# A change to a kernel

A Trainium2 kernel in Tile for eight cores. Each change is traced through the code before it is run; then its result is given, and at the end why.

## The inputs

From the reference program:

~~~python
kernel_name = 'mk_adaln_d1_jaxref_r8_db7c1e'
~~~

The reference program's inputs, by name, type and shape, before any split over the cores:

~~~text
L0_attn_x: bfloat16 [16, 256, 128]
L0_attn_Wqkv: bfloat16 [128, 384]
L0_attn_bqkv: bfloat16 [384]
L0_attn_Wln: bfloat16 [128, 128]
L0_attn_bln: bfloat16 [128]
L0_ffn_Wqkv: bfloat16 [6, 128, 3072]
L0_ffn_q_scale: bfloat16 [6, 64]
L0_ffn_k_scale: bfloat16 [6, 64]
L0_ffn_Wo: bfloat16 [6, 1024, 128]
L0_ffn_ln_g: bfloat16 [6, 128]
L0_ffn_ln_b: bfloat16 [6, 128]
L0_ffn_W1: bfloat16 [6, 128, 682]
L0_ffn_b1: bfloat16 [6, 682]
L0_ffn_W2: bfloat16 [6, 341, 128]
L0_ffn_b2: bfloat16 [6, 128]
L0_c: bfloat16 [16, 128]
L0_wmod: bfloat16 [128, 768]
~~~

## The kernel

This version passes the check below. Parts that the changes do not touch are left out, as marked.

~~~python
import math
import ml_dtypes
import numpy as np
import concourse.bass as bass
import concourse.tile as tile
from concourse import mybir
BF = mybir.dt.bfloat16
F32 = mybir.dt.float32
I32 = mybir.dt.int32
ACT = mybir.ActivationFunctionType
OP = mybir.AluOpType
AX = mybir.AxisListType
DEPTH = 6
# ... lines 14 to 19 left out
def _rot_tables():
    half = np.arange(0, 64, 2, dtype=np.float64)
    inv = 1.0 / 10000.0 ** (half / 64)
# ... lines 23 to 38 left out
def _consts():
# ... lines 40 to 45 left out
    one = np.ones((128, 1))
# ... lines 47 to 64 left out
def schedule(ops, slots, preopen=(), lag=0.0, stats=None, hold=0.0, beta=0.0):
# ... lines 66 to 72 left out
    for o in ops:
        for d in o["deps"]:
            users[d].append(o["i"])
# ... lines 76 to 86 left out
    while ready or pend:
        best = None
        for i, t in ready.items():
# ... lines 90 to 96 left out
            st = max(t, free_at[e], now)
            if e == "A" and o["table"] and table not in (None, o["table"]):
                st_ = st + SWITCH
            else:
                st_ = st
            key = (st_ + beta * prio[i], prio[i])
            if best is None or key < best[0]:
                best = (key, i, st, st_)
        nxt = min(pend)[0] if pend else None
        if best is None or (nxt is not None and nxt <= best[3]):
# ... lines 107 to 112 left out
            for u in users[i]:
                same = ops[u]["e"] == ops[i]["e"]
                arrive[u] = max(arrive[u], f + (SAME[ops[i]["e"]] if same else LAT) + (2000 if ops[i]["e"] == "S" else 0))
# ... lines 116 to 119 left out
        _, i, st, st_ = best
# ... lines 121 to 125 left out
        if e == "A" and o["table"]:
# ... lines 127 to 132 left out
        pend.append((f, i))
        order.append((st_, len(order), i))
# ... lines 135 to 137 left out
def kernel(tc, ins, outs):
    nc = tc.nc
    out = outs[0]
    V, A, G, T, S = nc.vector, nc.scalar, nc.gpsimd, nc.tensor, nc.sync
# ... lines 142 to 144 left out
    with ExitStack() as es:
        P = lambda name, bufs, **k: es.enter_context(tc.tile_pool(name=name, bufs=bufs, **k))
        one = P("one", 1)
        wts = P("wts", 2)
        dbl = P("dbl", 2)
        sml = P("sml", 4)
        psW = P("psW", 3, space=bass.MemoryType.PSUM)
        psN = P("psN", 2, space=bass.MemoryType.PSUM)
        def wide(shape):
            return psW.tile(shape, F32, name="wide", tag="wide")
        def pa(shape, dt=F32):
            return psN.tile(shape, dt, name="nar", tag="nar")
        def pt(shape, dt=BF):
            return pa(shape, dt)
        fr_cm = tc.tile_pool(name="front", bufs=1)
        fr = fr_cm.__enter__()
        cst = one.tile([128, cst_d.shape[1]], BF, name="cst")
        S.dma_start(out=cst[:], in_=cst_d[:, :])
        I = cst[:, 0:128]
        NI = cst[:, 128:256]
        CEN = cst[:, 256:384]
        SEL = cst[:, 384:386]
        MEAN = cst[:, 386:387]
        ONE = cst[:, 387:388]
# ... lines 169 to 173 left out
        xt = fr.tile([128, 2, 2, 128], BF, name="xt")
        S.dma_start(out=xt[:], in_=x_in[:, :, :].rearrange("b (p t) f -> p b t f", t=2))
        rowsa = fr.tile([128, 128], BF, name="rowsa")
        V.memset(rowsa[:], 0.0)
        rows = fr.tile([128, 128], BF, name="rows")
# ... lines 179 to 181 left out
        def addrow(key, src, n, w=128, col=0, new=True, eng=None):
# ... lines 183 to 185 left out
            (eng or S).dma_start(out=rows[r0[key] : r0[key] + n, col : col + w], in_=src)
        wmod = fr.tile([128, 768], BF, name="wmod")
        wa = fr.tile([128, 384], BF, name="wa")
        bqk = fr.tile([1, 384], BF, name="bqk")
        wln = fr.tile([128, 128], BF, name="wln")
        A.dma_start(out=rowsa[0:2, :], in_=ins["L0_c"][:, :])
        A.dma_start(out=wmod[:], in_=ins["L0_wmod"][:, :])
        S.dma_start(out=wa[:], in_=ins["L0_attn_Wqkv"][:, :])
        S.dma_start(out=bqk[:], in_=ins["L0_attn_bqkv"][:].unsqueeze(0))
        A.dma_start(out=rowsa[2:5, :], in_=ins["L0_attn_bqkv"][:].rearrange("(a b) -> a b", a=3))
        A.dma_start(out=rowsa[5:6, :], in_=ins["L0_attn_bln"][:].unsqueeze(0))
        S.dma_start(out=wln[:], in_=ins["L0_attn_Wln"][:, :])
        def load_w(l):
            wq = wts.tile([128, 3072], BF, name="wq", tag="wq")
            S.dma_start(out=wq[:], in_=ins["L0_ffn_Wqkv"][l])
            wo = wts.tile([128, 8, 128], BF, name="wo", tag="wo")
            S.dma_start(out=wo[:], in_=ins["L0_ffn_Wo"][l].rearrange("(p r) c -> r p c", r=128))
            w1 = wts.tile([128, 2 * DI], BF, name="w1", tag="w1")
            S.dma_start(out=w1[:], in_=ins["L0_ffn_W1"][l])
            w2 = wts.tile([128, 3, 128], BF, name="w2", tag="w2")
            G.memset(w2[0:1, 2, :], 0.0)
            S.dma_start(out=w2[0:114, 0:2, :], in_=ins["L0_ffn_W2"][l, 0:228].rearrange("(c r) d -> r c d", r=114))
            S.dma_start(out=w2[1:114, 2, :], in_=ins["L0_ffn_W2"][l, 228:341])
# ... lines 209 to 216 left out
            for c, (o, n) in enumerate(CH):
                addrow("b1%d%d" % (half, c), ins["L0_ffn_b1"][:, half * DI + o : half * DI + o + n], DEPTH, n)
        W = {0: load_w(0)}
        rot = one.tile([128, 160, 128], BF, name="rot")
        for i in range(5):
            S.dma_start(out=rot[:, 32 * i : 32 * i + 32, :], in_=rot_d[:, 4096 * i : 4096 * i + 4096].rearrange("p (s c) -> p s c", c=128))
        def rsqrt_steps(ss, n, res, tag):
            d = {}
            def seed0():
                d["y"] = sml.tile([128, n], I32, name="yi", tag="yi" + tag)
                V.tensor_scalar(d["y"][:], ss().bitcast(I32), 1, None, op0=OP.logical_shift_right)
            def seed1():
                V.tensor_scalar(d["y"][:], d["y"][:], -1, 0x5F3759DF, op0=OP.mult, op1=OP.add)
                d["y"] = d["y"][:].bitcast(F32)
            def square():
                d["t"] = sml.tile([128, n], F32, name="t0", tag="t0" + tag)
                V.tensor_tensor(d["t"][:], d["y"], d["y"], op=OP.mult)
            def times():
                V.tensor_tensor(d["t"][:], d["t"][:], ss(), op=OP.mult)
            def poly():
                V.scalar_tensor_tensor(d["t"][:], d["t"][:], -10.0 / 3.0, d["t"][:], op0=OP.add, op1=OP.mult)
            def last():
                V.scalar_tensor_tensor(res(), d["t"][:], 5.0, d["y"], op0=OP.add, op1=OP.mult)
            return [seed0, seed1, square, times, poly, last]
# ... lines 241 to 246 stand in the diff
        V.tensor_copy(pva[:], pa_ps[:, 0:6])
# ... lines 248 to 253 stand in the diff
        V.tensor_copy(s_hi[:], silu[:])
        s_lo = fr.tile([128, 2], BF, name="s_lo")
        V.tensor_tensor(s_lo[:], silu[:], s_hi[:], op=OP.subtract)
        mod_ps = pa([128, 12])
        for j in range(6):
            T.matmul(mod_ps[:, 2 * j : 2 * j + 2], lhsT=wmod[:, 128 * j : 128 * j + 128], rhs=s_hi[:], start=True, stop=False)
            T.matmul(mod_ps[:, 2 * j : 2 * j + 2], lhsT=wmod[:, 128 * j : 128 * j + 128], rhs=s_lo[:], start=False, stop=True)
        mod = one.tile([128, 6, 2], F32, name="mod")
        V.tensor_copy(mod[:].rearrange("p a b -> p (a b)"), mod_ps[:])
        sc1 = one.tile([128, 2, 2], F32, name="sc1")
        for i, j in enumerate((1, 4)):
            V.tensor_scalar(sc1[:, i, :], mod[:, j, :], 1.0, None, op0=OP.add)
        gat = one.tile([128, 2, 2], F32, name="gat")
        sgn = fr.tile([128, 2, 2], F32, name="sgn")
        for i, j in enumerate((2, 5)):
            V.tensor_scalar(sgn[:, i, :], mod[:, j, :], 0.0, 2.0, op0=OP.is_ge, op1=OP.mult)
            V.tensor_scalar(sgn[:, i, :], sgn[:, i, :], -1.0, None, op0=OP.add)
            V.tensor_tensor(gat[:, i, :], mod[:, j, :], sgn[:, i, :], op=OP.mult)
            V.scalar_tensor_tensor(gat[:, i, :], gat[:, i, :], 0.25, sgn[:, i, :], op0=OP.max, op1=OP.mult)
        wm = sml.tile([128, 2], F32, name="wm")
        V.tensor_reduce(wm[:], wa[:, 0:256].rearrange("p (a b) -> p a b", b=128), axis=AX.X, op=OP.add)
        V.tensor_scalar(wm[:], wm[:], 1.0 / 128, None, op0=OP.mult)
        wc = fr.tile([128, 256], BF, name="wc")
        bm = sml.tile([1, 2], F32, name="bm")
        V.tensor_reduce(bm[:, 1:2], bqk[:, 128:256], axis=AX.X, op=OP.add)
        V.tensor_scalar(bm[:, 1:2], bm[:, 1:2], 1.0 / 128, None, op0=OP.mult)
        bc = fr.tile([1, 384], BF, name="bc")
        V.tensor_copy(bc[:, 256:384], bqk[:, 256:384])
        for i in range(2):
            V.tensor_scalar(wc[:, 128 * i : 128 * i + 128], wa[:, 128 * i : 128 * i + 128], wm[:, i : i + 1], None, op0=OP.subtract)
# ... lines 284 to 309 stand in the diff
        V.tensor_scalar(gb[:], gat[:, 0, :], BLN, None, op0=OP.mult)
        perm = lambda t, b: t[:, 256 * b : 256 * b + 256].rearrange("p (c t) -> p t c", t=2)
        for b in range(2):
# ... lines 313 to 403 stand in the diff
        V.tensor_scalar(qsg[:], qsg[:], -1.0, None, op0=OP.add)
        qsc = one.tile([128, 2 * DEPTH], F32, name="qsc")
        V.tensor_tensor(qsc[:], qk_col, qsg[:], op=OP.mult)
        V.scalar_tensor_tensor(qsc[:], qsc[:], 1e-8, qsg[:], op0=OP.max, op1=OP.mult)
        qin = one.tile([128, 2 * DEPTH], F32, name="qin")
        V.tensor_tensor(qin[:], qsc[:], qsc[:], op=OP.mult)
        V.reciprocal(qin[:], qin[:])
        V.tensor_scalar(qin[:], qin[:], 64.0 / 9.0, None, op0=OP.mult)
        gain = one.tile([128, DEPTH], F32, name="gain")
        V.tensor_scalar(gain[:], pv[:, r0["g"] : r0["g"] + DEPTH], 0.375, None, op0=OP.mult)
        sc2 = one.tile([128, 2], F32, name="sc2")
# ... lines 415 to 421 stand in the diff
        vbd = [one.tile([128, 4, 2, 2, 512], BF, name="vbd%d" % b) for b in range(2)]
        khx = one.tile([128, 16, 4, 96], BF, name="khx")
        G.memset(khx[:, :, 0, 0:32], 0.0)
        for b in range(2):
            G.memset(xs[0][b][64:128, 0:1], 0.0)
            G.memset(xb1[b][:, 0:1], 0.0)
            for i in range(2):
                G.memset(vbd[b][64 * i : 64 * i + 64, :, :, 1 - i, :], 0.0)
                G.memset(vbd[b][64 * i : 64 * i + 32, 0, 0, i, :], 0.0)
        def evac(eng, dst, src):
            if eng == "A":
# ... lines 433 to 461 stand in the diff
        def op(eng, ns, fn, r=(), w=(), take=(), give=(), table=None, b=0, kind=None):
            i = len(ops)
            deps = set()
            for k in r:
                deps.update(last_w.get(k, ()))
            for k in w:
                deps.update(readers.get(k, ()))
                deps.update(last_w.get(k, ()))
            for k in r:
                readers.setdefault(k, []).append(i)
            for k in w:
                if readers.get(k):
                    last_w[k] = [i]
                    readers[k] = []
                else:
                    last_w.setdefault(k, []).append(i)
            ops.append(dict(kind=kind, bonus=BONUS.get(kind, 0.0), e=eng, ns=ns, fn=fn, deps=deps, take=take, give=give, table=table, b=b, i=i))
        def pick(kind, default, cost):
            e = CHOICE.get(kind, default)
            return e, cost[e]
        D = {}
        SLOTS = dict(wide=3, nar=2, sq=4, pr=2, pT=2, o=2, ln=2, w=2)
        def act(n, ap=0):
            return 60 + 0.833 * n + 93 * ap
# ... lines 486 to 489 left out
        def project(l, b):
            B = "%d.%d." % (l, b)
            xa = xs[0][b]
            chain = []
            for r, role in enumerate("kq"):
# ... lines 495 to 497 left out
                for hf in range(2):
                    K = B + role + str(hf)
                    hs = slice(4 * hf, 4 * hf + 4)
                    def f1(K=K, wof=wof, hf=hf):
                        ps = D[K] = wide([128, 4, 256])
# ... lines 503 to 505 left out
                    eR, nR = pick("raw%s%d%d" % (role, hf, b), "A", {"A": act(1024, 1), "V": dve(1024)})
                    def f2(K=K, hs=hs, ci=ci, raw=raw, eR=eR):
                        if eR == "A":
                            A.activation(raw[:, hs, :], D[K][:], ACT.Copy, scale=qsc[:, ci : ci + 1])
                        else:
                            V.tensor_scalar(raw[:, hs, :], D[K][:], qsc[:, ci : ci + 1], None, op0=OP.mult)
                    eng, nS = pick("sq%s%d%d" % (role, hf, b), "V", {"V": 600, "G": 2060})
                    def f3(K=K, hs=hs, raw=raw, eng=eng):
                        sq = D[K + "sq"] = tl(sqp, [128, 4, 256], BF, "sq")
                        (G if eng == "G" else V).tensor_tensor(sq[:], raw[:, hs, :], raw[:, hs, :], op=OP.mult)
                    op("T", 4 * 131, f1, [("xs0", b), ("w", l)], [K + "ps"], take=[("wide", K)], b=b, kind="proj%s%d%d" % (role, hf, b))
                    op(eR, nR, f2, [K + "ps"], [("raw", role, hf, b)], give=[("wide", K)], b=b, kind="raw%s%d%d" % (role, hf, b))
                    op(eng, nS, f3, [("raw", role, hf, b)] + chain, [K + "sq"], take=[("sq", K)], b=b, kind="sq%s%d%d" % (role, hf, b))
                    chain = [K + "sq"]
                def f4(ci=ci, B=B, role=role):
                    ss_ps = D[B + "ss" + role] = pa([128, 2, 16])
                    for p in range(8):
                        sq = D[B + role + str(p // 4) + "sq"]
                        for t in range(2):
                            T.matmul(ss_ps[:, t, 2 * p : 2 * p + 2], lhsT=sq[:, p % 4, 128 * t : 128 * t + 128], rhs=sel2[:, ci, :], start=True, stop=True)
                Ks = [B + role + str(hf) for hf in range(2)]
                op("T", 16 * 30, f4, [K + "sq" for K in Ks], [B + "ss" + role], take=[("nar", B + "ss" + role)], give=[("sq", K) for K in Ks], b=b, kind="ss%s%d" % (role, b))
                norm(l, b, role)
            for gg in range(2):
                K = B + "v" + str(gg)
                def f1(K=K, gg=gg):
                    ps = D[K] = wide([128, 2, 512])
# ... lines 533 to 541 left out
                eV, nV = pick("v%d%d" % (gg, b), "A", {"A": act(1024), "V": dve(1024)})
                def f2(K=K, gg=gg, eV=eV):
                    evac(eV, vs[b][:, 2 * gg : 2 * gg + 2], D[K][:])
                op("T", 600, f1, [("xs0", b), ("w", l)], [K + "ps"], take=[("wide", K)], b=b, kind="projv%d%d" % (gg, b))
                op(eV, nV, f2, [K + "ps"], [("v", b, gg)], give=[("wide", K)], b=b, kind="v%d%d" % (gg, b))
            def f3():
                for e in range(2):
                    r = 64 * e
                    S.dma_start(out=vbd[b][r : r + 64, :, 1, e, :], in_=vs[b][r : r + 64])
                    S.dma_start(out=vbd[b][r : r + 32, 1:4, 0, e, :], in_=vs[b][r + 32 : r + 64, 0:3])
                    S.dma_start(out=vbd[b][r + 32 : r + 64, :, 0, e, :], in_=vs[b][r : r + 32])
            op("S", 2500, f3, [("v", b, 0), ("v", b, 1)], [("vbd", b)], b=b)
        def norm(l, b, role):
# ... lines 555 to 558 left out
            def f1():
                ss = D[B + "sss" + role] = sml.tile([128, 32], F32, name="ss", tag="ss")
                V.tensor_scalar(ss[:], D[B + "ss" + role][:].rearrange("p a b -> p (a b)"), 64.0 / 9.0 * 1e-24, None, op0=OP.max)
            op("V", 105, f1, [B + "ss" + role], [Kr + "0"], give=[("nar", B + "ss" + role)], b=b, kind="rs%s%d" % (role, b))
            steps = rsqrt_steps(lambda: D[B + "sss" + role][:], 32, lambda: rn[:].rearrange("p a b -> p (a b)"), "n%d" % b)
            for n, f in enumerate(steps):
                op("V", 105, f, [Kr + str(n)], [Kr + str(n + 1)] + ([("rn", role, b)] if n == 5 else []), b=b, kind="rs%s%d" % (role, b))
            for hf in range(2):
                K = B + "tb" + role + str(hf)
                hs = slice(4 * hf, 4 * hf + 4)
                def f2(K=K, hf=hf):
                    tb = D[K] = pt([128, 4, 256])
                    for p in range(4):
                        for t in range(2):
                            for e in range(2):
                                h = 8 * hf + 2 * p + e
                                T.transpose(tb[64 * e : 64 * e + 64, p, 128 * t : 128 * t + 128], rn[:, t, h : h + 1].broadcast_to([128, 64]), I)
# ... lines 576 to 579 left out
        def rotate(l):
            B = "%d." % l
            for role, tab, s0, chunks in (("k", 32, -32, 6), ("q", 96, 0, 4)):
                src = rawj[role][:].rearrange("p a (g s) -> p (a g) s", s=64)
                src3 = rawj[role][:].rearrange("p a (b u s) -> p (a b) u s", b=2, s=64)
                dep = [("hat", role, hf, b) for hf in range(2) for b in range(2)]
                for c in range(chunks):
                    K = B + "rot" + role + str(c)
                    ext = role == "k" and c < 2
                    n = 48 if ext else 64
                    eng, nE = pick("rev%s%d" % (role, c), "VA"[c % 2], {"A": act(16 * n), "V": dve(16 * n)})
                    def f1(K=K, c=c, src=src, src3=src3, tab=tab, s0=s0, ext=ext):
                        ps = D[K] = wide([128, 16, 64])
                        for s in range(16):
# ... lines 594 to 596 left out
                            else:
                                T.matmul(ps[:, s, :], lhsT=rot[:, tab + pos, :], rhs=src[:, :, pos], start=True, stop=True)
                    def f2(K=K, c=c, role=role, ext=ext, eng=eng):
                        ps = D[K]
                        cs = slice(16 * c, 16 * c + 16)
# ... lines 602 to 607 left out
                    op("T", 16 * 33, f1, dep, [K], take=[("wide", K)], b=2, kind="rot%s%d" % (role, c))
                    op(eng, nE, f2, [K], [("r", role)], give=[("wide", K)], b=2, kind="rev%s%d" % (role, c))
        def attend(l, b, t):
# ... lines 611 to 613 left out
            def f1():
                s_ps = D[B + "s"] = wide([128, 2, 8, 64])
                for p in range(8):
                    for e in range(2):
                        pr = slice(64 * e, 64 * e + 64)
# ... lines 619 to 627 left out
                for e in range(2):
                    pr = slice(64 * e, 64 * e + 64)
                    T.matmul(s_ps[:, e], lhsT=PICK[t][pr], rhs=MASK[pr].unsqueeze(1).broadcast_to([64, 8, 64]), start=False, stop=True)
            def f2():
                mx = D[B + "mx"] = sml.tile([128, 2, 8], BF, name="mx", tag="mx")
                V.tensor_reduce(mx[:].rearrange("p a b -> p (a b)"), D[B + "s"][:].rearrange("p a b k -> p (a b) k"), axis=AX.X, op=OP.max)
            def f3():
                for e in range(2):
                    T.matmul(D[B + "s"][:, e], lhsT=NI, rhs=D[B + "mx"][:, e].unsqueeze(2).broadcast_to([128, 8, 64]), start=False, stop=True, skip_group_check=True)
            def f4():
                pr_sb = D[B + "pr"] = tl(dbl, [128, 8, 128], BF, "pr_sb")
                A.activation(pr_sb[:].rearrange("p a (e k) -> p e a k", e=2), D[B + "s"][:], ACT.Exp)
            def f5():
                p_T = D[B + "p_T"] = pt([128, 8, 128])
                for c in range(8):
                    T.transpose(p_T[:, c, :], D[B + "pr"][:, c, :], I)
            U = "%d%d" % (t, b)
            eP, nP = pick("pT" + U, "V", {"A": act(1024), "V": dve(1024, 0.52)})
            eO, nO = pick("oT" + U, "A", {"A": act(1024), "V": dve(1024, 0.52)})
            def f6():
                pT = D[B + "pT"] = tl(dbl, [128, 8, 128], BF, "pT")
                evac(eP, pT[:], D[B + "p_T"][:])
            def f7():
                den = D[B + "den"] = pa([128, 16])
                for p in range(8):
                    T.matmul(den[:, 2 * p : 2 * p + 2], lhsT=D[B + "pT"][:, p, :], rhs=SEL, start=True, stop=True)
            def f8():
                rd = D[B + "rd"] = sml.tile([128, 16], F32, name="rd", tag="rd")
                V.reciprocal(rd[:], D[B + "den"][:])
            def f9():
                o_ps = D[B + "o"] = wide([128, 8, 2, 64])
                pT = D[B + "pT"]
                for p in range(8):
                    for j in range(4):
                        jr = slice(32 * j, 32 * j + 32)
                        T.matmul(
                            o_ps[jr, p],
# ... lines 665 to 669 left out
            def f10():
                o_sb = D[B + "osb"] = tl(dbl, [128, 16, 64], BF, "o_sb")
                V.tensor_tensor(o_sb[:], D[B + "o"][:].rearrange("p i h d -> p (i h) d"), D[B + "rd"][:].unsqueeze(2).broadcast_to([128, 16, 64]), op=OP.mult)
            def f11():
                o_T = D[B + "o_T"] = pt([128, 8, 128])
                for c in range(8):
                    T.transpose(o_T[:, c, :], D[B + "osb"][:, 2 * c : 2 * c + 2, :].rearrange("p a b -> p (a b)"), I)
            def f12():
                evac(eO, oTs[b][:, :, 128 * t : 128 * t + 128], D[B + "o_T"][:])
            op("T", 790, f1, [("r", "k"), ("r", "q")], [B + "s"], take=[("wide", B + "s")], b=b, kind="S" + U)
            op("V", dve(1024), f2, [B + "s"], [B + "mx"], b=b, kind="mx" + U)
            op("T", 530, f3, [B + "mx"], [B + "s2"], b=b, kind="ni" + U)
            op("A", act(1024), f4, [B + "s2"], [B + "pr"], take=[("pr", B)], give=[("wide", B + "s")], table="exp", b=b, kind="exp" + U)
# ... lines 683 to 686 left out
            op("T", 720, f9, [B + "pT", B + "den", ("vbd", b)], [B + "o"], take=[("wide", B + "o")], give=[("pT", B)], b=b, kind="av" + U)
            op("V", dve(1024), f10, [B + "o", B + "rd"], [B + "osb"], take=[("o", B)], give=[("wide", B + "o")], b=b, kind="o" + U)
            op("T", 530, f11, [B + "osb"], [B + "o_T"], take=[("nar", B + "o_T")], give=[("o", B)], b=b, kind="OT" + U)
            op(eO, nO, f12, [B + "o_T"], [("oT", b, t)], give=[("nar", B + "o_T")], b=b, kind="oT" + U)
        def shift_ops(i, b):
            def f1():
                A.copy(xs[i][b][0:64, :], xT[b][0:64, :])
            def f2():
                G.tensor_copy(xs[i][b][64:128, 1:256], xT[b][64:128, 0:255])
            op("A", act(256), f1, [("xT", b)], [("xs%d" % i, b)], b=b, kind="sh%d" % b)
            op("G", 340, f2, [("xT", b)], [("xs%d" % i, b)], b=b, kind="sh%d" % b)
        def ffn(l, b):
            B = "%d.%d." % (l, b)
            def f1():
                y_ps = D[B + "y"] = pa([128, 256])
                for p in range(8):
                    T.matmul(y_ps[:], lhsT=W[l][1][:, p, :], rhs=oTs[b][:, p, :], start=(p == 0), stop=(p == 7))
            def f2():
                V.tensor_tensor(xb1[b][:, 1:257], D[B + "y"][:], xT[b][:], op=OP.add)
            def f2b():
                V.tensor_tensor(xT[b][:], D[B + "y"][:], xT[b][:], op=OP.add)
            op("T", 8 * 131, f1, [("oT", b, 0), ("oT", b, 1), ("w", l)], [B + "y"], take=[("nar", B + "y")], b=b, kind="f1.%d" % b)
            op("V", dve(256), f2, [B + "y", ("xT", b)], [("xb1", b)], b=b, kind="f2.%d" % b)
            op("V", dve(256), f2b, [B + "y", ("xb1", b)], [("xT", b)], give=[("nar", B + "y")], b=b, kind="f3.%d" % b)
            def g1():
                c_ps = D[B + "c"] = pa([128, 256])
                T.matmul(c_ps[:], lhsT=CLO, rhs=xb1[b][:, 1:257], start=True, stop=False)
                T.matmul(c_ps[:], lhsT=CHI, rhs=xb1[b][:, 0:256], start=False, stop=True)
            def g2():
                sq = D[B + "lsq"] = tl(dbl, [128, 256], BF, "lsq")
                A.activation(sq[:], D[B + "c"][:], ACT.Square)
            def g3():
                xc = D[B + "lxc"] = tl(dbl, [128, 256], BF, "lxc")
                V.tensor_copy(xc[:], D[B + "c"][:])
            def g4():
                v_ps = D[B + "lv"] = pa([128, 2])
                for t in range(2):
                    T.matmul(v_ps[:, t : t + 1], lhsT=D[B + "lsq"][:, 128 * t : 128 * t + 128], rhs=MEAN, start=True, stop=True)
            def g5():
                var = D[B + "lvar"] = sml.tile([128, 2], F32, name="lvar", tag="lvar")
                V.tensor_scalar(var[:], D[B + "lv"][:], 1e-5, None, op0=OP.add)
            def lrs():
                rs = D[B + "rs"] = sml.tile([128, 2], BF, name="lrs", tag="lrs")
                return rs[:]
            def g6():
                rb = D[B + "rb"] = pt([128, 256])
                for t in range(2):
                    T.transpose(rb[:, 128 * t : 128 * t + 128], D[B + "rs"][:, t : t + 1].broadcast_to([128, 128]), I)
            def g7():
                xg = D[B + "xg"] = tl(dbl, [128, 256], BF, "xg")
                V.tensor_tensor(xg[:], D[B + "rb"][:], D[B + "lxc"][:], op=OP.mult)
                V.tensor_scalar(xg[:], xg[:], gain[:, l : l + 1], vec("b", l), op0=OP.mult, op1=OP.add)
            op("T", 262, g1, [("xb1", b)], [B + "c"], take=[("nar", B + "c")], b=b, kind="f4.%d" % b)
            op("A", act(256), g2, [B + "c"], [B + "lsq"], take=[("ln", B)], b=b, kind="f5.%d" % b)
            op("V", dve(256), g3, [B + "c", B + "lsq"], [B + "lxc"], give=[("nar", B + "c")], b=b, kind="f6.%d" % b)
            op("T", 60, g4, [B + "lsq"], [B + "lv"], take=[("nar", B + "lv")], b=b, kind="f7.%d" % b)
            op("V", 75, g5, [B + "lv"], [B + "l0"], give=[("nar", B + "lv")], b=b, kind="f8.%d" % b)
            for n, f in enumerate(rsqrt_steps(lambda: D[B + "lvar"][:], 2, lrs, "l%d" % b)):
                op("V", 75, f, [B + "l%d" % n], [B + "l%d" % (n + 1)] + ([B + "rs"] if n == 5 else []), b=b, kind="f9.%d" % b)
            op("T", 110, g6, [B + "rs"], [B + "rb"], take=[("nar", B + "rb")], b=b, kind="f10.%d" % b)
            op("V", 600, g7, [B + "rb", B + "lxc"], [B + "xg"], give=[("nar", B + "rb")], b=b, kind="f11.%d" % b)
            for h in (1, 0):
                for c, (o, n) in enumerate(CH):
                    def f3(h=h, c=c, o=o, n=n):
                        if not c:
                            D[B + "h%d" % h] = wide([128, 3, 256])
                        T.matmul(D[B + "h%d" % h][0:n, c, :], lhsT=W[l][2][:, h * DI + o : h * DI + o + n], rhs=D[B + "xg"][:], start=True, stop=True)
                    op("T", 131, f3, [B + "xg", ("w", l)], [B + "h%d%d" % (h, c), B + "ho%d" % h], take=[] if c else [("wide", B + "h%d" % h)], b=b, kind="f12.%d" % b)
            for c, (o, n) in enumerate(CH):
                def f4(c=c, n=n):
                    if not c:
                        D[B + "gl"] = tl(dbl, [128, 3, 256], BF, "gl")
                    A.activation(D[B + "gl"][0:n, c], D[B + "h1"][0:n, c], ACT.Gelu, bias=vec("b11%d" % c, l)[0:n])
                def f5(c=c, n=n):
                    if not c:
                        D[B + "uu"] = tl(dbl, [128, 3, 256], BF, "uu")
                    V.scalar_tensor_tensor(D[B + "uu"][0:n, c], D[B + "h0"][0:n, c], vec("b10%d" % c, l)[0:n], D[B + "gl"][0:n, c], op0=OP.add, op1=OP.mult)
                def f6(c=c):
                    if not c:
                        D[B + "y2"] = pa([128, 256])
                    T.matmul(D[B + "y2"][:], lhsT=W[l][3][0:114, c, :], rhs=D[B + "uu"][0:114, c, :], start=(c == 0), stop=(c == 2))
                last = c == 2
                op("A", act(256, 1), f4, [B + "h1%d" % c], [B + "gl%d" % c, B + "glo"], give=[("wide", B + "h1")] if last else [], table="gelu", b=b, kind="f13.%d" % b)
                op("V", 400, f5, [B + "h0%d" % c, B + "gl%d" % c], [B + "uu%d" % c, B + "uuo"], give=[("wide", B + "h0")] if last else [], b=b, kind="f14.%d" % b)
                op("T", 131, f6, [B + "uu%d" % c, ("w", l)], [B + "y2"], take=[] if c else [("nar", B + "y2")], give=[("ln", B)] if last else [], b=b, kind="f15.%d" % b)
            def f7():
                V.scalar_tensor_tensor(xT[b][:], D[B + "y2"][:], vec("b2", l), xT[b][:], op0=OP.add, op1=OP.add)
            op("V", dve(256) + 60, f7, [B + "y2"], [("xT", b)], give=[("nar", B + "y2")], b=b, kind="f16.%d" % b)
            if l + 1 < DEPTH:
                shift_ops(0, b)
        def load_op(l):
            def f():
                W[l] = load_w(l)
            op("S", 3500, f, [], [("w", l)], take=[("w", l)], b=-1)
        def free_w(l):
            op("-", 0, lambda: None, [("xT", 0), ("xT", 1)], [], give=[("w", l)], b=-1)
        rawj = {r: mn.tile([128, 8, 512], BF, name="raw" + r) for r in "kq"}
        raws = {r: [rawj[r][:, :, 256 * b : 256 * b + 256] for b in range(2)] for r in "kq"}
        qh = mn.tile([128, 64, 64], BF, name="qh")
# ... lines 786 to 795 stand in the diff
            for b in range(2):
                project(l, b)
            rotate(l)
            for t in range(2):
                for b in range(2):
                    attend(l, b, t)
            for b in range(2):
                ffn(l, b)
            free_w(l)
        order = schedule(ops, dict(SLOTS, w=2), preopen=[("w", 0)])
# ... lines 806 to 823 stand in the diff
~~~

## The check

Each version is built for the chip and then run in the instruction-level simulator with its race detector on. The run must end, and the outputs must be finite and agree with the reference within bounds. A version can fail by a data race, a semaphore race, a deadlock, NaN or inf, wrong values, a read of memory that it has not written, or a refusal by the build. The simulator fills memory that was never written with NaN and refuses most reads of bytes that still belong to an earlier tile. Tile gives a tile its slot at its first write; tiles of one tag take their slots in the order in which the code first writes them, while other ready work may be reordered; a deadlock over slots is found when the kernel is built.

## Change 1, to the kernel above

~~~diff
--- before.py
+++ after.py
@@ -241,6 +241,16 @@
         def rsqrt(ss, n, res, tag):
             for f in rsqrt_steps(lambda: ss, n, lambda: res, tag):
                 f()
+        st = sml.tile([128, 4, 6], F32, name="st")
+        mv = sml.tile([128, 4, 2], F32, name="mv")
+        for i in range(4):
+            V.bn_stats(st[:, i, :], xt[:, i // 2, i % 2, :])
+        for i in range(4):
+            V.bn_aggr(mv[:, i, :], st[:, i, :])
+        var = sml.tile([128, 4], F32, name="var")
+        V.tensor_scalar(var[:], mv[:, :, 1], 1e-5, None, op0=OP.add)
+        rstd = sml.tile([128, 4], F32, name="rstd")
+        rsqrt(var[:], 4, rstd[:], "s")
         pa_ps = pt([128, 128])
         T.transpose(pa_ps[:], rowsa[:], I)
         pva = one.tile([128, 6], F32, name="pva")
@@ -248,6 +258,14 @@
         bq_b = fr.tile([128, 1], BF, name="bq_b")
         V.tensor_copy(bq_b[:], pa_ps[:, 2:3])
         BV, BLN = pva[:, 4:5], pva[:, 5:6]
+        xn = fr.tile([128, 4, 128], BF, name="xn")
+        xT_ps = psW.tile([128, 4, 128], BF, name="wide", tag="wide")
+        hT_ps = psW.tile([128, 4, 128], BF, name="wide", tag="wide")
+        for i in range(4):
+            T.transpose(xT_ps[:, i, :], xt[:, i // 2, i % 2, :], I)
+        for i in range(4):
+            V.tensor_scalar(xn[:, i, :], xt[:, i // 2, i % 2, :], mv[:, i, 0:1], rstd[:, i : i + 1], op0=OP.subtract, op1=OP.mult)
+            T.transpose(hT_ps[:, i, :], xn[:, i, :], I)
         silu = fr.tile([128, 2], F32, name="silu")
         A.activation(silu[:], pva[:, 0:2], ACT.Silu)
         s_hi = fr.tile([128, 2], BF, name="s_hi")
@@ -284,26 +302,8 @@
         V.tensor_scalar(bc[:, 128:256], bqk[:, 128:256], bm[:, 1:2], None, op0=OP.subtract)
         ones_row = fr.tile([1, 128], BF, name="ones_row")
         V.memset(ones_row[:], 1.0)
-        st = sml.tile([128, 4, 6], F32, name="st")
-        mv = sml.tile([128, 4, 2], F32, name="mv")
-        for i in range(4):
-            V.bn_stats(st[:, i, :], xt[:, i // 2, i % 2, :])
-        for i in range(4):
-            V.bn_aggr(mv[:, i, :], st[:, i, :])
-        var = sml.tile([128, 4], F32, name="var")
-        V.tensor_scalar(var[:], mv[:, :, 1], 1e-5, None, op0=OP.add)
-        rstd = sml.tile([128, 4], F32, name="rstd")
-        rsqrt(var[:], 4, rstd[:], "s")
         sca = sml.tile([128, 2], F32, name="sca")
         V.tensor_scalar(sca[:], sc1[:, 0, :], 0.375, None, op0=OP.mult)
-        xn = fr.tile([128, 4, 128], BF, name="xn")
-        xT_ps = pt([128, 4, 128])
-        hT_ps = pt([128, 4, 128])
-        for i in range(4):
-            T.transpose(xT_ps[:, i, :], xt[:, i // 2, i % 2, :], I)
-        for i in range(4):
-            V.tensor_scalar(xn[:, i, :], xt[:, i // 2, i % 2, :], mv[:, i, 0:1], rstd[:, i : i + 1], op0=OP.subtract, op1=OP.mult)
-            T.transpose(hT_ps[:, i, :], xn[:, i, :], I)
         x0T = fr.tile([128, 512], F32, name="x0T")
         hT = fr.tile([128, 512], BF, name="hT")
         gb = sml.tile([128, 2], F32, name="gb")
@@ -313,91 +313,12 @@
             V.tensor_scalar(perm(hT, b), hT_ps[:, 2 * b : 2 * b + 2, :], sca[:, b : b + 1], mod[:, 0, b : b + 1], op0=OP.mult, op1=OP.add)
         for b in range(2):
             A.activation(perm(x0T, b), xT_ps[:, 2 * b : 2 * b + 2, :], ACT.Identity, bias=gb[:, b : b + 1])
-        tok = lambda i: hT[:, 256 * (i // 2) + (i % 2) * 128 : 256 * (i // 2) + (i % 2) * 128 + 128]
-        q_ps = pa([128, 512])
-        T.matmul(q_ps[:], lhsT=wc[:, 0:128], rhs=hT[:], start=True, stop=True)
-        bc_ps = pa([128, 1])
-        T.matmul(bc_ps[:], lhsT=CEN, rhs=bq_b[:], start=True, stop=True)
-        bqc = sml.tile([128, 1], F32, name="bqc")
-        V.tensor_copy(bqc[:], bc_ps[:])
-        kv_in = wide([128, 4, 256])
-        for i in range(4):
-            T.matmul(kv_in[:, i, 0:128], lhsT=tok(i), rhs=wc[:, 128:256], start=True, stop=False)
-            T.matmul(kv_in[:, i, 128:256], lhsT=tok(i), rhs=wa[:, 256:384], start=False, stop=False)
-            T.matmul(kv_in[:, i, :], lhsT=ones_row[:], rhs=bc[:, 128:384], start=False, stop=True)
-        k2 = fr.tile([128, 4, 128], F32, name="k2")
-        s1 = sml.tile([128, 4], F32, name="s1")
-        for i in range(4):
-            A.activation(k2[:, i, :], kv_in[:, i, 0:128], ACT.Square, accum_out=s1[:, i : i + 1])
-        vv = fr.tile([128, 4, 128], BF, name="vv")
-        V.tensor_copy(vv[:], kv_in[:, :, 128:256])
-        q2T = fr.tile([128, 512], BF, name="q2T")
-        A.activation(q2T[:], q_ps[:], ACT.Square, bias=bqc[:])
-        inv = sml.tile([128, 4], F32, name="inv")
-        V.tensor_scalar(inv[:], s1[:], 1e-7, None, op0=OP.add)
-        V.reciprocal(inv[:], inv[:])
-        k2n = fr.tile([128, 4, 128], BF, name="k2n")
-        k2q = fr.tile([128, 4, 128], BF, name="k2q")
-        for b in range(2):
-            bs = slice(2 * b, 2 * b + 2)
-            V.tensor_tensor(k2n[:, bs, :], k2[:, bs, :], inv[:, bs].unsqueeze(2).broadcast_to([128, 2, 128]), op=OP.mult)
-        V.tensor_tensor(k2q[:], k2n[:], k2n[:], op=OP.mult)
-        kv_ps = wide([128, 2, 132])
-        for b in range(2):
-            for i in range(2):
-                T.matmul(kv_ps[:, b, 128:129], lhsT=k2q[:, 2 * b + i, :], rhs=ONE, start=(i == 0), stop=(i == 1))
-            for i in range(2):
-                T.matmul(kv_ps[:, b, 0:128], lhsT=k2n[:, 2 * b + i, :], rhs=vv[:, 2 * b + i, :], start=(i == 0), stop=(i == 1))
-        kss = sml.tile([128, 2], F32, name="kss")
-        V.tensor_scalar(kss[:], kv_ps[:, :, 128], 1e-24, None, op0=OP.max)
-        krn = sml.tile([128, 2], F32, name="krn")
-        rsqrt(kss[:], 2, krn[:], "k")
-        kvs = fr.tile([128, 2, 128], BF, name="kvs")
-        for b in range(2):
-            V.tensor_scalar(kvs[:, b, :], kv_ps[:, b, 0:128], krn[:, b : b + 1], 0.375 / 16, op0=OP.mult, op1=OP.mult)
-        q4T = fr.tile([128, 512], BF, name="q4T")
-        V.tensor_tensor(q4T[:], q2T[:], q2T[:], op=OP.mult)
-        qs_ps = pa([128, 2, 4])
-        for i in range(4):
-            T.matmul(qs_ps[:, 0, i : i + 1], lhsT=q2T[:, 128 * i : 128 * i + 128], rhs=ONE, start=True, stop=True)
-            T.matmul(qs_ps[:, 1, i : i + 1], lhsT=q4T[:, 128 * i : 128 * i + 128], rhs=ONE, start=True, stop=True)
-        qi = sml.tile([128, 4], F32, name="qi")
-        V.tensor_scalar(qi[:], qs_ps[:, 0, :], 1e-7, None, op0=OP.add)
-        V.reciprocal(qi[:], qi[:])
-        n2 = sml.tile([128, 4], F32, name="n2")
-        V.tensor_tensor(n2[:], qs_ps[:, 1, :], qi[:], op=OP.mult)
-        V.tensor_tensor(n2[:], n2[:], qi[:], op=OP.mult)
-        V.tensor_scalar(n2[:], n2[:], 1e-24, None, op0=OP.max)
-        rq = sml.tile([128, 4], F32, name="rq")
-        rsqrt(n2[:], 4, rq[:], "q")
-        V.scalar_tensor_tensor(rq[:], rq[:], 0.375, qi[:], op0=OP.mult, op1=OP.mult)
-        t2_ps = pa([128, 4, 128])
-        for i in range(4):
-            T.matmul(t2_ps[:, i, :], lhsT=q2T[:, 128 * i : 128 * i + 128], rhs=kvs[:, i // 2, :], start=True, stop=True)
-        u = fr.tile([128, 4, 128], BF, name="u")
-        uT_ps = pt([128, 4, 128])
-        for i in range(4):
-            V.scalar_tensor_tensor(u[:, i, :], t2_ps[:, i, :], rq[:, i : i + 1], vv[:, i, :], op0=OP.mult, op1=OP.add)
-            T.transpose(uT_ps[:, i, :], u[:, i, :], I)
-        uT = fr.tile([128, 512], BF, name="uT")
-        x1T = one.tile([128, 512], F32, name="x1T")
-        xb = one.tile([128, 512], BF, name="xb")
-        for b in range(2):
-            sl = slice(256 * b, 256 * b + 256)
-            V.tensor_copy(uT[:, sl], uT_ps[:, 2 * b : 2 * b + 2, :].rearrange("p a b -> p (a b)"))
-            o_ps = pa([128, 256])
-            T.matmul(o_ps[:], lhsT=wln[:], rhs=uT[:, sl], start=True, stop=True)
-            V.scalar_tensor_tensor(xb[:, sl], o_ps[:], gat[:, 0, b : b + 1], x0T[:, sl], op0=OP.mult, op1=OP.add)
-            V.scalar_tensor_tensor(x1T[:, sl], o_ps[:], gat[:, 0, b : b + 1], x0T[:, sl], op0=OP.mult, op1=OP.add)
         pv_ps = pt([128, 128])
         T.transpose(pv_ps[:], rows[:], I)
         pv = one.tile([128, 128], F32, name="pv")
         V.tensor_copy(pv[:], pv_ps[:])
         def vec(key, i=0):
             return pv[:, r0[key] + i : r0[key] + i + 1]
-        fr_cm.__exit__(None, None, None)
-        mn = P("main", 1)
-        sqp = P("sqp", 4)
         qk_col = pv[:, r0["qs"] : r0["qs"] + 2 * DEPTH]
         qsg = one.tile([128, 2 * DEPTH], F32, name="qsg")
         V.tensor_scalar(qsg[:], qk_col, 0.0, 2.0, op0=OP.is_ge, op1=OP.mult)
@@ -415,7 +336,86 @@
         V.tensor_scalar(sc2[:], sc1[:, 1, :], 0.375, None, op0=OP.mult)
         sel2 = one.tile([128, 2 * DEPTH, 2], BF, name="sel2")
         for i in range(2 * DEPTH):
-            V.tensor_scalar(sel2[:, i, :], SEL, qin[:, i : i + 1], None, op0=OP.mult)
+            G.tensor_scalar(sel2[:, i, :], SEL, qin[:, i : i + 1], None, op0=OP.mult)
+        tok = lambda i: hT[:, 256 * (i // 2) + (i % 2) * 128 : 256 * (i // 2) + (i % 2) * 128 + 128]
+        q_ps = pa([128, 512])
+        T.matmul(q_ps[:], lhsT=wc[:, 0:128], rhs=hT[:], start=True, stop=True)
+        bc_ps = pa([128, 1])
+        T.matmul(bc_ps[:], lhsT=CEN, rhs=bq_b[:], start=True, stop=True)
+        bqc = sml.tile([128, 1], F32, name="bqc")
+        V.tensor_copy(bqc[:], bc_ps[:])
+        kv_in = wide([128, 4, 256])
+        for i in range(4):
+            T.matmul(kv_in[:, i, 0:128], lhsT=tok(i), rhs=wc[:, 128:256], start=True, stop=False)
+            T.matmul(kv_in[:, i, 128:256], lhsT=tok(i), rhs=wa[:, 256:384], start=False, stop=False)
+            T.matmul(kv_in[:, i, :], lhsT=ones_row[:], rhs=bc[:, 128:384], start=False, stop=True)
+        k2 = fr.tile([128, 4, 128], F32, name="k2")
+        s1 = sml.tile([128, 4], F32, name="s1")
+        for i in range(4):
+            A.activation(k2[:, i, :], kv_in[:, i, 0:128], ACT.Square, accum_out=s1[:, i : i + 1])
+        vv = fr.tile([128, 4, 128], BF, name="vv")
+        V.tensor_copy(vv[:], kv_in[:, :, 128:256])
+        q2T = fr.tile([128, 512], BF, name="q2T")
+        A.activation(q2T[:], q_ps[:], ACT.Square, bias=bqc[:])
+        inv = sml.tile([128, 4], F32, name="inv")
+        V.tensor_scalar(inv[:], s1[:], 1e-7, None, op0=OP.add)
+        V.reciprocal(inv[:], inv[:])
+        k2n = fr.tile([128, 4, 128], BF, name="k2n")
+        k2q = fr.tile([128, 4, 128], BF, name="k2q")
+        for b in range(2):
+            bs = slice(2 * b, 2 * b + 2)
+            V.tensor_tensor(k2n[:, bs, :], k2[:, bs, :], inv[:, bs].unsqueeze(2).broadcast_to([128, 2, 128]), op=OP.mult)
+        V.tensor_tensor(k2q[:], k2n[:], k2n[:], op=OP.mult)
+        kv_ps = wide([128, 2, 132])
+        for b in range(2):
+            for i in range(2):
+                T.matmul(kv_ps[:, b, 128:129], lhsT=k2q[:, 2 * b + i, :], rhs=ONE, start=(i == 0), stop=(i == 1))
+            for i in range(2):
+                T.matmul(kv_ps[:, b, 0:128], lhsT=k2n[:, 2 * b + i, :], rhs=vv[:, 2 * b + i, :], start=(i == 0), stop=(i == 1))
+        kss = sml.tile([128, 2], F32, name="kss")
+        V.tensor_scalar(kss[:], kv_ps[:, :, 128], 1e-24, None, op0=OP.max)
+        krn = sml.tile([128, 2], F32, name="krn")
+        rsqrt(kss[:], 2, krn[:], "k")
+        kvs = fr.tile([128, 2, 128], BF, name="kvs")
+        for b in range(2):
+            V.tensor_scalar(kvs[:, b, :], kv_ps[:, b, 0:128], krn[:, b : b + 1], 0.375 / 16, op0=OP.mult, op1=OP.mult)
+        q4T = fr.tile([128, 512], BF, name="q4T")
+        V.tensor_tensor(q4T[:], q2T[:], q2T[:], op=OP.mult)
+        qs_ps = pa([128, 2, 4])
+        for i in range(4):
+            T.matmul(qs_ps[:, 0, i : i + 1], lhsT=q2T[:, 128 * i : 128 * i + 128], rhs=ONE, start=True, stop=True)
+            T.matmul(qs_ps[:, 1, i : i + 1], lhsT=q4T[:, 128 * i : 128 * i + 128], rhs=ONE, start=True, stop=True)
+        qi = sml.tile([128, 4], F32, name="qi")
+        V.tensor_scalar(qi[:], qs_ps[:, 0, :], 1e-7, None, op0=OP.add)
+        V.reciprocal(qi[:], qi[:])
+        n2 = sml.tile([128, 4], F32, name="n2")
+        V.tensor_tensor(n2[:], qs_ps[:, 1, :], qi[:], op=OP.mult)
+        V.tensor_tensor(n2[:], n2[:], qi[:], op=OP.mult)
+        V.tensor_scalar(n2[:], n2[:], 1e-24, None, op0=OP.max)
+        rq = sml.tile([128, 4], F32, name="rq")
+        rsqrt(n2[:], 4, rq[:], "q")
+        V.scalar_tensor_tensor(rq[:], rq[:], 0.375, qi[:], op0=OP.mult, op1=OP.mult)
+        t2_ps = pa([128, 4, 128])
+        for i in range(4):
+            T.matmul(t2_ps[:, i, :], lhsT=q2T[:, 128 * i : 128 * i + 128], rhs=kvs[:, i // 2, :], start=True, stop=True)
+        u = fr.tile([128, 4, 128], BF, name="u")
+        uT_ps = pt([128, 4, 128])
+        for i in range(4):
+            V.scalar_tensor_tensor(u[:, i, :], t2_ps[:, i, :], rq[:, i : i + 1], vv[:, i, :], op0=OP.mult, op1=OP.add)
+            T.transpose(uT_ps[:, i, :], u[:, i, :], I)
+        uT = fr.tile([128, 512], BF, name="uT")
+        x1T = one.tile([128, 512], F32, name="x1T")
+        xb = one.tile([128, 512], BF, name="xb")
+        for b in range(2):
+            sl = slice(256 * b, 256 * b + 256)
+            V.tensor_copy(uT[:, sl], uT_ps[:, 2 * b : 2 * b + 2, :].rearrange("p a b -> p (a b)"))
+            o_ps = pa([128, 256])
+            T.matmul(o_ps[:], lhsT=wln[:], rhs=uT[:, sl], start=True, stop=True)
+            V.scalar_tensor_tensor(xb[:, sl], o_ps[:], gat[:, 0, b : b + 1], x0T[:, sl], op0=OP.mult, op1=OP.add)
+            V.scalar_tensor_tensor(x1T[:, sl], o_ps[:], gat[:, 0, b : b + 1], x0T[:, sl], op0=OP.mult, op1=OP.add)
+        fr_cm.__exit__(None, None, None)
+        mn = P("main", 1)
+        sqp = P("sqp", 4)
         xT = [one.tile([128, 256], F32, name="xT%d" % b) for b in range(2)]
         xs = [[one.tile([128, 256], BF, name="xs%d" % b) for b in range(2)]]
         xb1 = [one.tile([128, 257], BF, name="xb1%d" % b) for b in range(2)]
@@ -433,29 +433,6 @@
                 A.copy(dst, src)
             else:
                 V.tensor_copy(dst, src)
-        def write_shift(i, b):
-            A.copy(xs[i][b][0:64, :], xT[b][0:64, :])
-            G.tensor_copy(xs[i][b][64:128, 1:256], xT[b][64:128, 0:255])
-        def layernorm(src):
-            c_ps = pa([128, 256])
-            T.matmul(c_ps[:], lhsT=CEN, rhs=src, start=True, stop=True)
-            sq = dbl.tile([128, 256], BF, name="lsq", tag="lsq")
-            A.activation(sq[:], c_ps[:], ACT.Square)
-            xc = dbl.tile([128, 256], BF, name="lxc", tag="lxc")
-            V.tensor_copy(xc[:], c_ps[:])
-            v_ps = pa([128, 2])
-            for t in range(2):
-                T.matmul(v_ps[:, t : t + 1], lhsT=sq[:, 128 * t : 128 * t + 128], rhs=MEAN, start=True, stop=True)
-            vv_ = sml.tile([128, 2], F32, name="lvar", tag="lvar")
-            V.tensor_scalar(vv_[:], v_ps[:], 1e-5, None, op0=OP.add)
-            rs = sml.tile([128, 2], BF, name="lrs", tag="lrs")
-            rsqrt(vv_[:], 2, rs[:], "l")
-            rb = pt([128, 256])
-            for t in range(2):
-                T.transpose(rb[:, 128 * t : 128 * t + 128], rs[:, t : t + 1].broadcast_to([128, 128]), I)
-            res = dbl.tile([128, 256], BF, name="lxn", tag="lxn")
-            V.tensor_tensor(res[:], rb[:], xc[:], op=OP.mult)
-            return res
         ops = []
         last_w, readers = {}, {}
         DMA_LAT = 2000
@@ -786,10 +763,29 @@
         rns = {r: [one.tile([128, 2, 16], BF, name="rn%s%d" % (r, b)) for b in range(2)] for r in "kq"}
         vs = [mn.tile([128, 4, 512], BF, name="vs%d" % b) for b in range(2)]
         oTs = [mn.tile([128, 8, 256], BF, name="oT%d" % b) for b in range(2)]
-        for b in range(2):
-            h = layernorm(xb[:, 256 * b : 256 * b + 256])
-            V.tensor_scalar(xT[b][:], h[:], sc2[:, b : b + 1], mod[:, 3, b : b + 1], op0=OP.mult, op1=OP.add)
-            write_shift(0, b)
+        c_ps = pa([128, 512])
+        for b in range(2):
+            T.matmul(c_ps[:, 256 * b : 256 * b + 256], lhsT=CEN, rhs=xb[:, 256 * b : 256 * b + 256], start=True, stop=True)
+        lsq2 = mn.tile([128, 512], BF, name="lsq2")
+        A.activation(lsq2[:], c_ps[:], ACT.Square)
+        lxc2 = mn.tile([128, 512], BF, name="lxc2")
+        V.tensor_copy(lxc2[:], c_ps[:])
+        v_ps = pa([128, 4])
+        for i in range(4):
+            T.matmul(v_ps[:, i : i + 1], lhsT=lsq2[:, 128 * i : 128 * i + 128], rhs=MEAN, start=True, stop=True)
+        var2 = sml.tile([128, 4], F32, name="var2")
+        V.tensor_scalar(var2[:], v_ps[:], 1e-5, None, op0=OP.add)
+        rs2 = sml.tile([128, 4], BF, name="rs2")
+        rsqrt(var2[:], 4, rs2[:], "s")
+        rb = pt([128, 512])
+        for i in range(4):
+            T.transpose(rb[:, 128 * i : 128 * i + 128], rs2[:, i : i + 1].broadcast_to([128, 128]), I)
+        for b in range(2):
+            sl = slice(256 * b, 256 * b + 256)
+            V.tensor_tensor(lxc2[:, sl], rb[:, sl], lxc2[:, sl], op=OP.mult)
+            V.tensor_scalar(xs[0][b][0:64, :], lxc2[0:64, sl], sc2[0:64, b : b + 1], mod[0:64, 3, b : b + 1], op0=OP.mult, op1=OP.add)
+            V.tensor_scalar(xs[0][b][64:128, 1:256], lxc2[64:128, 256 * b : 256 * b + 255], sc2[64:128, b : b + 1], mod[64:128, 3, b : b + 1], op0=OP.mult, op1=OP.add)
+            A.activation(xT[b][:], lxc2[:, sl], ACT.Identity, scale=sc2[:, b : b + 1], bias=mod[:, 3, b : b + 1])
         for l in range(DEPTH):
             if l:
                 load_op(l)
@@ -806,18 +802,21 @@
         with tc.manual_schedule():
             for i in order:
                 ops[i]["fn"]()
-        oo = one.tile([128, 512], BF, name="oo")
-        f_ps = pt([128, 4, 128])
-        for b in range(2):
-            sl = slice(256 * b, 256 * b + 256)
-            V.scalar_tensor_tensor(oo[:, sl], xT[b][:], gat[:, 1, b : b + 1], x1T[:, sl], op0=OP.mult, op1=OP.add)
-        for i in range(4):
-            T.transpose(f_ps[:, i, :], oo[:].rearrange("p (c t) -> p t c", t=4)[:, i, :], I)
-        mine = one.tile([128, 512], BF, name="mine")
-        V.tensor_copy(mine[:], f_ps[:].rearrange("p a b -> p (a b)"))
-        every = one.tile([128, 8, 512], BF, name="every")
-        with tc.collective(replica_groups=[list(range(8))], shared_outs=[every[:]], sems=1) as cc:
-            (recv,) = cc.sems
-            cc.remote_dma_broadcast_einops(every[:], mine[:], remote_sem=recv, repeat="R p f -> S p R f")
-            cc.wait_inc(recv, 16, acquire=[every[:]])
-        S.dma_start(out=out[:, :, :].rearrange("b n f -> (b n f)").rearrange("(r p f) -> p r f", r=8, p=128), in_=every[:])
+        every = [one.tile([128, 8, 256], BF, name="every%d" % b) for b in range(2)]
+        with tc.collective(replica_groups=[list(range(8))], shared_outs=[every[0][:], every[1][:]], sems=2) as cc:
+            mine = []
+            for b in range(2):
+                sl = slice(256 * b, 256 * b + 256)
+                oo = one.tile([128, 256], BF, name="oo%d" % b)
+                V.scalar_tensor_tensor(oo[:], xT[b][:], gat[:, 1, b : b + 1], x1T[:, sl], op0=OP.mult, op1=OP.add)
+                f_ps = pt([128, 2, 128])
+                for i in range(2):
+                    T.transpose(f_ps[:, i, :], oo[:].rearrange("p (c t) -> p t c", t=2)[:, i, :], I)
+                m = one.tile([128, 256], BF, name="mine%d" % b)
+                V.tensor_copy(m[:], f_ps[:].rearrange("p a b -> p (a b)"))
+                mine.append(m)
+                cc.remote_dma_broadcast_einops(every[b][:], m[:], remote_sem=cc.sems[b], repeat="R p f -> S p R f")
+            for b in range(2):
+                cc.wait_inc(cc.sems[b], 16, acquire=[every[b][:]])
+        for b in range(2):
+            S.dma_start(out=out[:, :, :].rearrange("(r b) n f -> b r (n f)", b=2)[b].rearrange("r (p f) -> p r f", p=128), in_=every[b][:])
~~~

### Trace

1. The hunks, in order.
 (a) `st`, `mv`, `var`, `rstd` and `rsqrt(var[:], 4, rstd[:], "s")` move ahead of `pa_ps`.
 (b) `xn`, `xT_ps`, `hT_ps` and eight transposes move ahead of `silu`; the two PSUM tiles go from tag `nar` to tag `wide`.
 (c) The old copies of both go.
 (d) `pv_ps`, `pv`, `vec`, `qsg`, `qsc`, `qin`, `gain`, `sc2` and `sel2` move ahead of the attention front, and `sel2` goes to GpSimd. `fr_cm.__exit__`, `mn` and `sqp` come after `x1T`.
 (e) `write_shift` and `layernorm` go.
 (f) One 512-column layernorm with `c_ps`, `lsq2`, `lxc2`, `v_ps`, `var2`, `rs2`, `rb`; `xs` is written by VectorE straight from `lxc2`, `xT` by ScalarE.
 (g) `every` splits in two [128, 8, 256] tiles, with two broadcasts and two semaphores.

2. Hunk (a). `V.bn_stats(st[:, i, :], xt[:, i // 2, i % 2, :])` needs `xt` from its DMA, issued above, and `rsqrt`, defined two lines above. With i = 0..3 the indices are (0,0), (0,1), (1,0), (1,1), all inside [2, 2]. `var` reads `mv[:, :, 1]` after four `bn_aggr`. The reuse of tags `yis` and `t0s` in (f) takes second buffers of the four in `sml`, with the same [128, 4] shape. Closed.

3. Hunk (b), PSUM size. A `wide` slot must hold `[128, 4, 256]` fp32, 4096 B, so three slots are 12288 B; two `nar` slots at 2048 B are 4096 B. The total is 16384 B, exactly the eight banks that the Trainium skill's PSUM page gives. `xT_ps` and `hT_ps` are 4·128·2 = 1024 B each and enlarge nothing.

4. Can `wide` jam? First writes in code order: `xT_ps` (slot 0), `hT_ps` (slot 1), `kv_in` (slot 2), `kv_ps` (waits for one). The last reads of `hT_ps` are the two `perm(hT, b)` lines; those of `xT_ps` are the two `perm(x0T, b)` activations. All precede `kv_in`, and they need only `sca`, `mod` and `gb`, which come from `mod_ps` in `nar`. Nothing they need waits for `kv_ps`, so it gets slot 0 or 1. After the front, `kv_in` and `kv_ps` are both fully read before the scheduled ops. No cycle.

5. Can `nar` jam? New order: `pa_ps`, `mod_ps`, `pv_ps`, `q_ps`, `bc_ps`, `qs_ps`, `t2_ps`, `uT_ps`, `o_ps` twice, `c_ps`, `v_ps`, `rb`. `pv_ps` needs `pa_ps` free: its readers are `pva` and `bq_b`, both early. `q_ps` needs `mod_ps` free: read by the copy into `mod`. `bc_ps` follows `pv`'s copy. `qs_ps` follows `bqc`; `t2_ps` follows the `q2T` activation, which is emitted before it. `uT_ps` follows the `qi` and `n2` reads of `qs_ps`. The first `o_ps` follows the fourth `u`; the second follows the first's two reads or the last read of `uT_ps`. Program order therefore always has a free slot.

6. Accumulation flags in moved tiles. `kv_in[:, i, 128:256]` uses `start=False` after `kv_in[:, i, 0:128]` with `start=True`. Row i is 1024 B, so rows 0 and 1 share a bank. For i = 0 the start clears the bank's bits, the second matmul finds clear bits and overwrites, and the third adds. For i = 1 the start clears bits again, but row 0 is already complete and bits, not data, are cleared. The new slot number does not matter, because each row opens with a start.

7. Hunk (d), who writes before the first read? `pv` reads `rows`, whose memset and `addrow` DMAs stand above `W = {0: load_w(0)}`; some of those lines are left out, but the move stays below them. `sc2` reads `sc1[:, 1, :]`, written after `mod`. `qin` is written before `sel2`. Every name has its writer above.

8. Is `G.tensor_scalar(sel2[:, i, :], SEL, qin[:, i : i + 1], ...)` legal? `sel2`, `cst` and `qin` are all SBUF; the Trainium skill's GPSIMD page bars PSUM and allows ordinary elementwise work such as this multiply there. Each Q7 core reads and writes its own partitions, and the consumer is a TensorE matmul that Tile synchronises. The operand partitions all start at 0. Shape [128, 2] at bytes 4i is aligned. No fault found.

9. Does any `fr` tile get read after `fr_cm.__exit__`? Of the tiles made above it, reads after it touch `xb`, `x1T`, `mod`, `sc2`, `gat`, `pv`, `qsc`, `sel2`, `gain`, `rot` and `cst` (pool `one`) and the weights `W[0]` (pool `wts`). `wln`, `uT`, `x0T`, `vv`, `hT` and `rows` have their last reads above it. Closed by the position of the exit after the `x1T` loop.

10. Removed helpers. `layernorm` and `write_shift` were called only in the loop that (f) replaces; `shift_ops` carries its own copies. The space change is `lxn` gone (2·512 B) and `lsq2`, `lxc2` added (2·1024 B): net +1024 B. A rough total: `rot` 40960, `vbd` 32768, `khx` 12288, `every` 8192, `wts` 20648, `dbl` 21504, `mn` 40960 + 2048, `sqp` 8192, small tiles about 19000, together near 206.6 thousand of about 212,800. That is over 5 KiB of slack.

11. Hunk (f), `c_ps` is 512 fp32, 2048 B, one bank. The matmul for b = 1 has `start=True` in the bank that holds b = 0: it clears bits only, and b = 0 was one finished matmul, so its data stays. ScalarE (`lsq2`) and VectorE (`lxc2`) both read that bank. Could they collide? Tile's bank tracker orders same-bank accesses of two engines within a tensor, so they are serialised.

12. The statistics: `v_ps[:, i]` covers tokens 128i..128i+127; i = 0, 1 belong to b = 0 and i = 2, 3 to b = 1. `rb[:, 128 * i : ...]` transposes `rs2[:, i]` broadcast along its free axis, so every partition holds the token row. `lxc2[:, sl]` for b = 1 is columns 256..511 against the same `rb` columns. In-place `tensor_tensor` has identical element addresses, with one PSUM input only. Correct.

13. `xs`: rows 0:64 get all 256 columns; rows 64:128 get columns 1..255 from token columns 256b..256b+254, 255 on both sides. Column 0 is zeroed by `G.memset(xs[0][b][64:128, 0:1], 0.0)` above, on other bytes. The scalars `sc2[64:128, b : b + 1]` and `mod[64:128, 3, b : b + 1]` start at the same partition as the input. `xT` as Identity with scale and bias pointers is scale·in + bias, which is the affine of the old code. Fully written, with no NaN bytes left.

14. Hunk (g), indices. For one b, token = 2c + t; `f_ps[c, t, feature]` goes to `m[c, 128t + feature]`, so the flat index is 256c + f = 128·token + feature. The store takes `"(r b) n f -> b r (n f)"`, giving batch 2r + b, then p = 128, f = 256: element 256p + f. The destination is [128, 8, 256], matching `every[b]`. The old flat split in eight also gave rank r batches 2r and 2r+1. Agreement.

15. Semaphores. Could one broadcast's increments meet the other's wait? Broadcast b names `cc.sems[b]`, and the wait names `cc.sems[b]` with 16 and acquires only `every[b]`. Each semaphore carries one broadcast per sender, as `recv` did. Both waits precede the stores. The Trainium skill's DMA page asks for one semaphore per in-flight slot, and here each `every[b]` has its own. Both buffers are listed in `shared_outs`. They are new tiles with no earlier reader, so early arrival from a peer overwrites nothing in use.

16. Compute now stands inside the collective block. `f_ps` takes `nar` twice, each freed by its copy to `m`; `oo` and `mine` have separate names. No core's send depends on its own receive, since both broadcasts precede the first `wait_inc`. How the block lowers the VectorE and TensorE work is not printed; no printed line makes a cycle.

17. Weighing. No step leaves a fault. The riskiest new access is the pair of remote writes into `every[0]` and `every[1]`, closed by `cc.wait_inc(cc.sems[b], 16, acquire=[every[b][:]])`. The slot moves and the direct `xs` writes also hold. The forecast is a pass, with the remaining doubt on the GpSimd operand form and the work inside the collective block.

Verdict before the run: it passes the check (chance of passing: 87 in 100).

### Result

The version passed the check.

## Why change 1 passed

A near version deadlocked:

~~~text
concourse.bass_interp.DeadlockException: Deadlock detected!
Tile nar_211 (needed by I-212, InstMatmult from kernel.py::277) is waiting for a slot of tag 'nar' (without tag= or offset=, a tile's tag is its name) of pool 'psN' (bufs=2); all of that tag's slots are held by nar_191, nar_192.
If the tiles on a line above must be live at the same time, raise bufs= for their tag or give some of them another tag.
Core 0, ins I-213, InstMatmult from kernel.py::278 deadlocked waiting for instruction I-212, InstMatmult from kernel.py::277 to start in instruction I-213
[cut]
~~~

From that version to this one:

~~~diff
--- before.py
+++ after.py
@@ -260,6 +260,6 @@
         BV, BLN = pva[:, 4:5], pva[:, 5:6]
         xn = fr.tile([128, 4, 128], BF, name="xn")
-        xT_ps = pt([128, 4, 128])
-        hT_ps = pt([128, 4, 128])
+        xT_ps = psW.tile([128, 4, 128], BF, name="wide", tag="wide")
+        hT_ps = psW.tile([128, 4, 128], BF, name="wide", tag="wide")
         for i in range(4):
             T.transpose(xT_ps[:, i, :], xt[:, i // 2, i % 2, :], I)
~~~

The risky move puts the `xT_ps` and `hT_ps` transposes ahead of `mod_ps`. Both tiles stay live until the `perm(hT, b)` and `perm(x0T, b)` lines. Those lines need `sca`, `mod` and `gb`, all of which need `mod_ps` copied out first.

`psN` has `bufs=2` for tag `nar`. In the near version both tiles come from `pt`, so they fill both slots once `pa_ps` is free, and `mod_ps` then has none. The message says so: `nar_211`, needed by matmul I-212, waits while `nar_191` and `nar_192` hold the tag. It names no variables, but counted on from the hunk header `@@ -248,6 +258,14 @@` its lines 277 and 278 are the two `T.matmul` lines of the `mod_ps` loop, so `nar_211` is `mod_ps`. The other `nar` tiles printed before it are `pa_ps`, `xT_ps` and `hT_ps`; the readers of `pa_ps` wait for none of the others, so it is freed, and the two holders are `xT_ps` and `hT_ps`.

`psW.tile([128, 4, 128], BF, name="wide", tag="wide")` puts both in the three-slot tag. Then `nar` serves `mod_ps`, `kv_in` takes the third `wide` slot, and `kv_ps` gets one after the `perm` reads. Before the change, position protected the `pt` lines: they stood after `V.tensor_copy(mod[:].rearrange("p a b -> p (a b)"), mod_ps[:])`. The deciding rule, slots of a tag against live tiles, comes from the code and the message.

The trace in hindsight. The forecast was right. Steps 3 to 5 decided it: 3·4096 + 2·2048 = 16384 B, and a free slot for each first write in code order. Step 2 is false in "and `rsqrt`, defined two lines above": `V.bn_stats` needs no `rsqrt`; the call `rsqrt(var[:], 4, rstd[:], "s")` does, and the definition stands above it, so the finding holds. Step 4 is false in "which come from `mod_ps` in `nar`": `gb` also needs `BLN`, from `pva` and so from `pa_ps`; that tile is freed early, so the finding stands. Step 16 stands: both broadcasts precede the first `wait_inc`, which by default itself executes nothing and holds no engine. Step 10 rests on a guess of "about 19000" for small tiles, with `cst` and others partly unprinted. The result settles that the build accepts the GpSimd `tensor_scalar` and the compute inside the collective block; a chip run was not run.

To carry over. When PSUM tiles are moved earlier in a kernel, list which tiles of their tag are first written before their last read, and check whether that last read depends on any of those; with two slots, two such holders already block the tile they need.
